# A change to a kernel

A Trainium2 kernel in Tile for eight cores. Each change is traced through the code before it is run; then its result is given, and at the end why.

## The inputs

From the reference program:

~~~python
kernel_name = 'mk_cond_seq_d2_seqx_r2_2882f8'
~~~

The reference program's inputs, by name, type and shape, before any split over the cores:

~~~text
x: bfloat16 [2, 2048, 512]
cond_1024: bfloat16 [2, 512]
L0_cond_w_scale: bfloat16 [512, 512]
L0_cond_w_offset: bfloat16 [512, 512]
L0_cond_wq: bfloat16 [512, 512]
L0_cond_wk: bfloat16 [512, 512]
L0_cond_wv: bfloat16 [512, 512]
L0_cond_wo: bfloat16 [512, 512]
L0_cond_mlp_ln_scale: bfloat16 [512]
L0_cond_w1: bfloat16 [512, 2048]
L0_cond_w2: bfloat16 [2048, 512]
L1_cond_attention_weights: bfloat16 [512, 16]
L1_cond_temperature: bfloat16 [1, 1, 16]
L1_cond_values: bfloat16 [512, 16, 64]
L1_cond_operator: bfloat16 [1024, 512]
L1_cond_ff1: bfloat16 [1024, 512]
L1_cond_ff1_bias: bfloat16 [1, 1, 512]
L1_cond_ff2: bfloat16 [512, 512]
L1_cond_ff2_bias: bfloat16 [1, 1, 512]
L1_cond_ln_gamma: bfloat16 [512]
L1_cond_ln_beta: bfloat16 [512]
~~~

## The kernel

This version passes the check below. Parts that the changes do not touch are left out, as marked.

~~~python
import numpy as np
import concourse.bass as bass
from concourse import mybir
dt = mybir.dt
F32, F16, BF16, I32 = dt.float32, dt.float16, dt.bfloat16, dt.int32
AF = mybir.ActivationFunctionType
ALU = mybir.AluOpType
AX = mybir.AxisListType
PSUM = bass.MemoryType.PSUM
GROUPS = [list(range(8))]
DELTA = 70.0
QSCALE = float(1.0 / np.sqrt(512.0))
GELU_C = float(np.sqrt(2.0 / np.pi))
def input_shard_spec():
    b = ("core_a",)
    h = ("core_b", "hbm")
    return {
        "x": (b, None, None),
        "cond_1024": (b, None),
        "L0_cond_wq": (None, h),
        "L0_cond_wk": (None, h),
        "L0_cond_wv": (None, h),
        "L1_cond_operator": (("core_a", "core_b", "hbm"), None),
    }
def _tables():
    f16 = np.float16
    inv = 10000.0 ** (-np.arange(0, 32, 2, dtype=np.float64) / 32)
    pos = (np.arange(4)[:, None, None] * 128 + np.arange(4)[None, :, None] * 512
           + np.arange(128)[None, None, :]).reshape(-1)
    grid = inv[:, None] * pos[None, :].astype(np.float64)
    cos = np.tile(np.repeat(np.cos(grid), 2, axis=0), (4, 1))
    sin = np.tile(np.repeat(np.sin(grid), 2, axis=0), (4, 1))
    cs = np.stack([cos, sin], axis=1).astype(f16)
    ident = np.eye(128, dtype=f16)
# ... lines 35 to 44 left out
    for h in range(16):
        sel[h, 64 * h:64 * h + 64] = 1.0
    percore = np.zeros((8, 128, 512 + 16), np.float32)
    for r in range(8):
        percore[r, :, :512] = (r % 4) * 512 + 1 + np.arange(512)
        for s in range(8):
            same = s // 4 == r // 4
            percore[r, :, 512 + s] = 1.0 if same and s < r else 0.0
            percore[r, :, 520 + s] = 0.0 if same else -3.0e38
    return cs, c16, sel, percore
class Window:
    def __init__(self, start, end, steps):
        self.start, self.end, self.steps, self.pos = start, end, steps, 0
    def emit(self, hs):
        n = len(self.steps)
        if hs >= self.end:
            due = n
        elif hs < self.start:
            due = 0
        else:
            due = min(n, int(np.ceil(n * (hs + 1 - self.start) / (self.end - self.start))))
        while self.pos < due:
            self.pos += 1
            self.steps[self.pos - 1]()
def kernel(tc, ins, outs):
    nc = tc.nc
    out = outs[0]
    V, S, G, T, SY = nc.vector, nc.scalar, nc.gpsimd, nc.tensor, nc.sync
    cs_t, c16, sel, percore = _tables()
    cs_d, c16_d = nc.inline_tensor(cs_t, "cs_t"), nc.inline_tensor(c16, "c16_t")
    sel_d, pc_d = nc.inline_tensor(sel, "sel_t"), nc.inline_tensor(percore, "pc_t")
    with (
        tc.sbuf_pool(name="w", bufs=1) as wp,
        tc.sbuf_pool(name="act", bufs=1) as ap,
        tc.sbuf_pool(name="tmp", bufs=2) as tp,
        tc.sbuf_pool(name="pt", bufs=3) as ptp,
        tc.tile_pool(name="ps_s", bufs=2, space=PSUM) as pss,
        tc.tile_pool(name="ps_y", bufs=1, space=PSUM) as psy,
        tc.tile_pool(name="ps_m", bufs=2, space=PSUM) as psm,
    ):
        def mps(dtype=F32):
            return psm.tile([128, 512], dtype, tag="m", name="m_ps")
        xr = ins["x"][0].rearrange("(r c p) d -> c p r d", r=4, c=4, p=128)
        xall = ap.tile([128, 4, 4, 512], BF16, name="xall", tag="xt")
        xt = [xall[:, tb] for tb in range(4)]
        for tb in range(4):
            SY.dma_start(out=xt[tb], in_=xr[tb])
        condT = wp.tile([128, 4], BF16, name="condT")
        S.dma_start(out=condT[:], in_=ins["cond_1024"][0].rearrange("(t p) -> p t", p=128))
        wso = wp.tile([128, 8, 512], BF16, name="wso", tag="wso")
        S.dma_start(out=wso[:, 0:4, :], in_=ins["L0_cond_w_scale"].rearrange("(t p) n -> p t n", p=128))
        S.dma_start(out=wso[:, 4:8, :], in_=ins["L0_cond_w_offset"].rearrange("(t p) n -> p t n", p=128))
        wqkv = wp.tile([128, 4, 384], BF16, name="wqkv", tag="wqkv")
        for i, n in enumerate(("k", "q", "v")):
            S.dma_start(out=wqkv[:, :, 128 * i:128 * i + 128],
                        in_=ins["L0_cond_w" + n].rearrange("(t p) n -> p t n", p=128))
        c16s = wp.tile([128, 1024], F16, name="c16s")
        G.dma_start(out=c16s[:], in_=c16_d[:])
        ident, rot, tri = c16s[:, 0:128], c16s[:, 128:256], c16s[:, 256:512]
        ind = c16s[0:4, 512:1024]
        css = wp.tile([128, 2, 2048], F16, name="css", tag="cs")
        for tb in range(4):
            G.dma_start(out=css[:, :, 512 * tb:512 * tb + 512], in_=cs_d[:, :, 512 * tb:512 * tb + 512])
        def loadw(ap_, shape, name, tag=None):
            t = wp.tile(shape, BF16, name=name, **({"tag": tag} if tag else {}))
            SY.dma_start(out=t[:], in_=ap_.rearrange("(t p) n -> p t n", p=128))
            return t
        def small_loads():
            d = {}
            pid = SY.partition_id()
            d["xo"] = ap.tile([128, 4, 512], BF16, name="xo")
            SY.dma_start(out=d["xo"][:], in_=ins["x"][0, bass.ds((pid % 4) * 512, 512), :]
                         .rearrange("(t p) d -> p t d", p=128))
            d["wo"] = loadw(ins["L0_cond_wo"], [128, 4, 512], "wo")
            d["w1"] = loadw(ins["L0_cond_w1"], [128, 4, 2048], "w1", "w1")
            d["w2"] = loadw(ins["L0_cond_w2"], [128, 16, 512], "w2", "w2")
            d["aw"] = loadw(ins["L1_cond_attention_weights"], [128, 4, 16], "aw")
            d["val"] = loadw(ins["L1_cond_values"].rearrange("d h k -> d (h k)"), [128, 4, 1024], "val", "cs")
            d["ff1"] = loadw(ins["L1_cond_ff1"], [128, 8, 512], "ff1", "wso")
            d["ff2"] = loadw(ins["L1_cond_ff2"], [128, 4, 512], "ff2")
            d["pcs"] = wp.tile([128, 528], F32, name="pcs")
            SY.dma_start(out=d["pcs"][:], in_=pc_d[bass.ds(pid, 1)].rearrange("a p f -> (a p) f"))
            d["sels"] = wp.tile([16, 1024], F16, name="sels")
            SY.dma_start(out=d["sels"][:], in_=sel_d[:])
            def colvec(ap1, n, name):
                t = wp.tile([128, n], BF16, name=name)
                SY.dma_start(out=t[:], in_=ap1.rearrange("(t p) -> p t", p=128))
                f = wp.tile([128, n], F32, name=name + "f")
                G.tensor_copy(out=f[:], in_=t[:])
                return f
            d["lnsc"] = colvec(ins["L0_cond_mlp_ln_scale"], 4, "lnsc")
            d["f1b"] = colvec(ins["L1_cond_ff1_bias"][0, 0], 4, "f1b")
            tmpb = wp.tile([16, 1], BF16, name="tmpb")
            SY.dma_start(out=tmpb[:], in_=ins["L1_cond_temperature"][0, 0].rearrange("(p o) -> p o", o=1))
            d["tempf"] = wp.tile([16, 1], F32, name="tempf")
            G.tensor_copy(out=d["tempf"][:], in_=tmpb[:])
            rows = wp.tile([128, 3, 512], BF16, name="rows", tag="wqkv")
            def rowvec(ap1, i):
                SY.dma_start(out=rows[:, i, :], in_=ap1.rearrange("(o n) -> o n", o=1).broadcast_to([128, 512]))
                return rows[:, i, :]
            d["f2b"] = rowvec(ins["L1_cond_ff2_bias"][0, 0], 0)
            d["gam"] = rowvec(ins["L1_cond_ln_gamma"], 1)
            d["bet"] = rowvec(ins["L1_cond_ln_beta"], 2)
            d["opT"] = wp.tile([128, 4, 128], BF16, name="opT")
            SY.dma_start_transpose(out=d["opT"][:], in_=ins["L1_cond_operator"][:, :])
            return d
        ones = wp.tile([128, 32], BF16, name="ones")
        V.memset(ones[:], 1.0)
        eps6 = wp.tile([128, 1], F32, name="eps6")
        V.memset(eps6[:], 1e-6)
        kp = ap.tile([128, 2, 2048], F16, name="kp", tag="kp")
        for hh in range(2):
            G.memset(kp[64 * hh + 32:64 * hh + 33, :, :], 1.0)
        qp = [ap.tile([128, 2, 512], F16, name=f"qp{j}", tag=f"qp{j}") for j in range(4)]
        ysend = [ap.tile([128, 8, 128], F16, name=f"ysend{j}") for j in range(2)] * 2
        yrecv = [ap.tile([128, 8, 128], F16, name=f"yrecv{j}") for j in range(4)]
        k16 = ap.tile([128, 2048], F16, name="k16")
        q16 = ap.tile([128, 2048], F16, name="q16")
        v16 = ap.tile([128, 16, 128], BF16, name="v16")
        def rsqrt_newton(dst, var, n, eps, its=2):
            v = tp.tile([128, n], F32, name="nw_v")
            i = tp.tile([128, n], I32, name="nw_i")
            a = tp.tile([128, n], F32, name="nw_a")
            V.tensor_scalar(v[:], var, eps, None, op0=ALU.add)
            V.tensor_single_scalar(i[:], v[:].bitcast(I32), 1, op=ALU.logical_shift_right)
            V.tensor_scalar(dst.bitcast(I32), i[:], -1, 1597463007, op0=ALU.mult, op1=ALU.add)
            for _ in range(its):
                V.tensor_tensor(out=a[:], in0=dst, in1=dst, op=ALU.mult)
                V.tensor_tensor(out=a[:], in0=a[:], in1=v[:], op=ALU.mult)
                V.tensor_scalar(a[:], a[:], -0.5, 1.5, op0=ALU.mult, op1=ALU.add)
                V.tensor_tensor(out=dst, in0=dst, in1=a[:], op=ALU.mult)
        xn, xnT = {}, {}
        def ln_dve_stats(tb):
            st = tp.tile([128, 4, 6], F32, name="st")
            mv = tp.tile([128, 4, 2], F32, name="mv")
            rstd = tp.tile([128, 4], F32, name="rstd")
            def stat(t):
                V.bn_stats(out=st[:, t, :], in_=xt[tb][:, t, :])
                V.bn_aggr(out=mv[:, t, :], in_=st[:, t, :])
            def fin():
                rsqrt_newton(rstd[:], mv[:, :, 1], 4, 1e-5)
                xn[tb] = tp.tile([128, 4, 512], F16, name="xn", tag="g4")
            def apply(t):
                V.tensor_scalar(xn[tb][:, t, :], xt[tb][:, t, :], mv[:, t, 0:1], rstd[:, t:t + 1],
                                op0=ALU.subtract, op1=ALU.mult)
            return ([lambda t=t: stat(t) for t in range(4)] + [fin]
                    + [lambda t=t: apply(t) for t in range(4)])
        def ln_act_stats(tb):
            sx = tp.tile([128, 4], F32, name="sx")
            sxx = tp.tile([128, 4], F32, name="sxx")
            mean = tp.tile([128, 4], F32, name="mean")
            m2 = tp.tile([128, 4], F32, name="m2")
            var = tp.tile([128, 4], F32, name="var")
            rstd = tp.tile([128, 4], F32, name="rstd")
            nmr = tp.tile([128, 4], F32, name="nmr")
            for t in range(4):
                junk = tp.tile([128, 512], BF16, name="junk", tag="h2")
                S.activation(junk[:], xt[tb][:, t, :], AF.Copy, accum_out=sx[:, t:t + 1])
                S.activation(junk[:], xt[tb][:, t, :], AF.Square, accum_out=sxx[:, t:t + 1])
            V.tensor_scalar(mean[:], sx[:], 1.0 / 512, None, op0=ALU.mult)
            V.tensor_tensor(out=m2[:], in0=mean[:], in1=mean[:], op=ALU.mult)
            V.scalar_tensor_tensor(out=var[:], in0=sxx[:], scalar=1.0 / 512, in1=m2[:], op0=ALU.mult, op1=ALU.subtract)
            rsqrt_newton(rstd[:], var[:], 4, 1e-5)
            V.scalar_tensor_tensor(out=nmr[:], in0=mean[:], scalar=-1.0, in1=rstd[:], op0=ALU.mult, op1=ALU.mult)
            xn[tb] = tp.tile([128, 4, 512], F16, name="xn", tag="g4")
            for t in range(4):
                S.activation(xn[tb][:, t, :], xt[tb][:, t, :], AF.Identity, scale=rstd[:, t:t + 1], bias=nmr[:, t:t + 1])
        def xbar(tb):
            xnT[tb] = tp.tile([128, 4, 512], F16, name="xnT")
            for t in range(4):
                SY.dma_start_transpose(out=xnT[tb][:, :, 128 * t:128 * t + 128], in_=xn[tb][:, t, :])
        for f in ln_dve_stats(0):
            f()
        xnT[0] = tp.tile([128, 4, 512], F16, name="xnT")
        for d in range(4):
            tps = mps(F16)
            for t in range(4):
                T.transpose(tps[:, 128 * t:128 * t + 128], xn[0][:, t, 128 * d:128 * d + 128], ident)
            if d % 2:
                V.tensor_copy(out=xnT[0][:, d, :], in_=tps[:])
            else:
                S.copy(xnT[0][:, d, :], tps[:])
        so_ps = mps()
        for i in range(2):
            for m in range(4):
                for k in range(4):
                    T.matmul(so_ps[:, 4 * i + m:4 * i + m + 1], lhsT=wso[:, 4 * i + k, 128 * m:128 * m + 128],
                             rhs=condT[:, k:k + 1], start=(k == 0), stop=(k == 3))
        so = wp.tile([128, 8], F32, name="so")
        V.tensor_copy(out=so[:], in_=so_ps[:, 0:8])
        off16 = wp.tile([128, 4, 1], F16, name="off16")
        V.tensor_copy(out=off16[:, :, 0], in_=so_ps[:, 4:8])
        w16 = wp.tile([128, 4, 384], F16, name="w16")
# ... lines 238 to 244 left out
        for k in range(4):
            T.matmul(ob_ps[:, 0:128], lhsT=off16[:, k, :].broadcast_to([128, 128]), rhs=wqkv[:, k, 256:384],
                     start=(k == 0), stop=(k == 3))
        ob = wp.tile([128, 2], F32, name="ob")
        V.tensor_copy(out=ob[:, 0:1], in_=ob_ps[:, 128:129])
        V.tensor_scalar(ob[:, 1:2], ob_ps[:, 129:130], QSCALE, None, op0=ALU.mult)
        obv = wp.tile([128, 128], F32, name="obv")
        V.tensor_copy(out=obv[:], in_=ob_ps[:, 0:128])
        def qkv(tb, early=False):
            blk = slice(512 * tb, 512 * tb + 512)
            raw = {}
            st = []
            def proj(i):
                ps = mps()
                for k in range(4):
                    T.matmul(ps[:], lhsT=w16[:, k, 128 * i:128 * i + 128], rhs=xnT[tb][:, k, :],
                             start=(k == 0), stop=(k == 3))
                raw[i] = tp.tile([128, 512], F16, name="raw", tag="u0")
                if early:
                    S.activation(raw[i][:], ps[:], AF.Identity, scale=QSCALE if i else 1.0, bias=ob[:, i:i + 1])
                else:
                    V.tensor_scalar(raw[i][:], ps[:], QSCALE if i else 1.0, ob[:, i:i + 1], op0=ALU.mult, op1=ALU.add)
            def rope(i):
                ps = mps()
                T.matmul(ps[:], lhsT=rot, rhs=raw[i][:], start=True, stop=True)
                t1 = tp.tile([128, 512], F16, name="t1", tag="u1")
                t2 = tp.tile([128, 512], F16, name="t2", tag="u2")
                (V if early else G).tensor_tensor(out=t1[:], in0=raw[i][:], in1=css[:, 0, blk], op=ALU.mult)
                V.tensor_tensor(out=t2[:], in0=ps[:], in1=css[:, 1, blk], op=ALU.mult)
                dst = q16 if i else k16
                V.tensor_tensor(out=dst[:, blk], in0=t1[:], in1=t2[:], op=ALU.add)
            def pad(i, h):
                hh, p = h % 2, h // 2
                if i:
                    G.tensor_copy(out=qp[tb][64 * hh:64 * hh + 32, p, :], in_=q16[32 * h:32 * h + 32, blk])
                else:
                    G.tensor_copy(out=kp[64 * hh:64 * hh + 32, p, blk], in_=k16[32 * h:32 * h + 32, blk])
            vps = {}
            def vproj(t0):
                if t0 == 0:
                    vps[0] = mps()
                for t in (t0, t0 + 1):
                    for k in range(4):
                        T.matmul(vps[0][:, 128 * t:128 * t + 128], lhsT=xnT[tb][:, k, 128 * t:128 * t + 128],
                                 rhs=w16[:, k, 256:384], start=(k == 0), stop=(k == 3))
            def vout():
                V.tensor_tensor(out=v16[:, 4 * tb:4 * tb + 4, :], in0=vps[0][:].rearrange("p (a b) -> p a b", a=4),
                                in1=obv[:].rearrange("p (o b) -> p o b", o=1).broadcast_to([128, 4, 128]), op=ALU.add)
            st = [lambda: proj(0), lambda: proj(1), lambda: rope(0), lambda: rope(1)]
            st += [lambda h=h: pad(0, h) for h in range(4)]
            st += [lambda: vproj(0), lambda: vproj(2), vout]
            st += [lambda h=h: pad(1, h) for h in range(4)]
            return st
        def rowmax(j):
            mx = tp.tile([128, 4, 4], F32, name="mx")
            cn = tp.tile([128, 4, 4], F16, name="cn")
            def one(r, h):
                ps = mps()
                hs = slice(32 * h, 32 * h + 32)
                T.matmul(ps[:], lhsT=q16[hs, 512 * j + 128 * r:512 * j + 128 * r + 128], rhs=k16[hs, 0:512],
                         start=True, stop=True)
                V.reduce_max(mx[:, r, h:h + 1], ps[:], axis=AX.X)
            def fin():
                V.tensor_scalar(cn[:], mx[:], -1.0, -DELTA, op0=ALU.mult, op1=ALU.add)
                ps = mps()
                for r in range(4):
                    T.matmul(ps[0:4, 128 * r:128 * r + 128], lhsT=cn[:, r, :], rhs=ident, start=True, stop=True)
                crow = tp.tile([4, 512], F16, name="crow", tag="h2T")
                V.tensor_copy(out=crow[:], in_=ps[0:4, :])
                for h in range(4):
                    hh, p = h % 2, h // 2
                    SY.dma_start(out=qp[j][64 * hh + 32:64 * hh + 33, p, :], in_=crow[h:h + 1, :])
            return [lambda r=r, h=h: one(r, h) for r in range(4) for h in range(4)] + [fin]
        for f in qkv(0, early=True):
            f()
        ln_act_stats(1)
        xbar(1)
        for f in rowmax(0):
            f()
        pts, ysum = {}, {}
        def scores(j, kt, p):
            if p == 0:
                pts[j, kt] = ptp.tile([128, 4, 512], BF16, name="pt")
            ps = pss.tile([128, 1024], F32, tag="s", name="s_ps")
            for hh in range(2):
                T.matmul(ps[:, 512 * hh:512 * hh + 512], lhsT=kp[64 * hh:64 * hh + 33, p, 128 * kt:128 * kt + 128],
                         rhs=qp[j][64 * hh:64 * hh + 33, p, :], start=True, stop=True)
            S.activation(pts[j, kt][:, 2 * p:2 * p + 2, :].rearrange("p a b -> p (a b)"), ps[:], AF.Exp)
        def pv(j, kt, which):
            if kt == 0 and which == 0:
                ysum[j] = (psy.tile([128, 512], F32, name="y_ps"), psy.tile([128, 512], F32, name="z_ps"))
            acc = ysum[j][which]
            for h in range(4):
                T.matmul(acc[32 * h:32 * h + 32, :], lhsT=(ones[:] if which else v16[:, kt, 32 * h:32 * h + 32]),
                         rhs=pts[j, kt][:, h, :], start=(kt == 0), stop=(kt == 15), tile_position=(0, 32 * h))
        gb = (V.partition_id() // 4) * 4
        st_ = {}
        def send(j):
            y_ps, z_ps = ysum[j]
            rs = tp.tile([128, 512], F32, name="rs", tag="rs")
            V.reciprocal(out=rs[:], in_=z_ps[:])
            V.tensor_tensor(out=ysend[j][:, bass.ds(gb, 4), :], in0=y_ps[:].rearrange("p (a b) -> p a b", a=4),
                            in1=rs[:].rearrange("p (a b) -> p a b", a=4), op=ALU.mult)
            inc = cc.remote_dma_broadcast_einops(yrecv[j][:], ysend[j][:], remote_sem=cc.sems[j],
                                                 rearrange="R p S f -> S p R f")
            cc.wait_inc(cc.sems[j], inc, acquire=[yrecv[j][:]])
        x2 = ap.tile([128, 4, 512], F32, name="x2", tag="x2")
        x2b = ap.tile([128, 4, 512], BF16, name="x2b")
        x2T = ap.tile([128, 4, 512], BF16, name="x2T")
        att = ap.tile([16, 512], F32, name="att")
        def mlp(j, last):
            L = {}
            def s_wo():
                yT = tp.tile([128, 4, 128], F16, name="yT", tag="yT")
                V.tensor_copy(out=yT[:], in_=yrecv[j][:, bass.ds(gb, 4), :])
                ps = mps()
                for g in range(4):
                    T.matmul(ps[:], lhsT=yT[:, g, :], rhs=D["wo"][:, g, :], start=(g == 0), stop=(g == 3))
                L["x1"] = tp.tile([128, 512], F32, name="x1", tag="x1")
                V.tensor_tensor(out=L["x1"][:], in0=ps[:], in1=D["xo"][:, j, :], op=ALU.add)
            def s_ln():
                x1 = L["x1"]
                st2 = tp.tile([128, 6], F32, name="st2")
                mv2 = tp.tile([128, 2], F32, name="mv2")
                V.bn_stats(out=st2[:], in_=x1[:])
                V.bn_aggr(out=mv2[:], in_=st2[:])
                rstd2 = tp.tile([128, 1], F32, name="rstd2")
                rsqrt_newton(rstd2[:], mv2[:, 1:2], 1, 1e-5)
                L["h2"] = tp.tile([128, 512], F16, name="h2", tag="h2")
                V.tensor_scalar(L["h2"][:], x1[:], mv2[:, 0:1], rstd2[:], op0=ALU.subtract, op1=ALU.mult)
            def s_tr():
                tps = mps(F16)
                for d in range(4):
                    T.transpose(tps[:, 128 * d:128 * d + 128], L["h2"][:, 128 * d:128 * d + 128], ident)
                L["h2T"] = tp.tile([128, 4, 128], F16, name="h2T", tag="h2T")
                for d in range(4):
                    V.tensor_scalar(L["h2T"][:, d, :], tps[:, 128 * d:128 * d + 128], D["lnsc"][:, d:d + 1], None,
                                    op0=ALU.mult)
                L["gT"] = tp.tile([128, 16, 128], BF16, name="gT", tag="g4")
            def s_w1(f4, half):
                if half == 0:
                    L["u"] = mps()
                ps = L["u"]
                for f in (2 * half, 2 * half + 1):
                    for d in range(4):
                        T.matmul(ps[:, 128 * f:128 * f + 128],
                                 lhsT=D["w1"][:, d, 128 * (4 * f4 + f):128 * (4 * f4 + f) + 128],
                                 rhs=L["h2T"][:, d, :], start=(d == 0), stop=(d == 3))
                if half == 0:
                    return
                dst = L["gT"][:, 4 * f4:4 * f4 + 4, :].rearrange("p a b -> p (a b)")
                if last:
                    S.activation(dst, ps[:], AF.Gelu_apprx_tanh)
                    return
                ub = tp.tile([128, 512], F16, name="ub", tag="u0")
                sq = tp.tile([128, 512], F16, name="sq", tag="u1")
                th = tp.tile([128, 512], F16, name="th", tag="u2")
                V.tensor_copy(out=ub[:], in_=ps[:])
                V.tensor_tensor(out=sq[:], in0=ub[:], in1=ub[:], op=ALU.mult)
                V.tensor_scalar(sq[:], sq[:], 0.044715, 1.0, op0=ALU.mult, op1=ALU.add)
                V.tensor_tensor(out=sq[:], in0=sq[:], in1=ub[:], op=ALU.mult)
                S.activation(th[:], sq[:], AF.Tanh, scale=GELU_C)
                V.tensor_scalar(th[:], th[:], 1.0, None, op0=ALU.add)
                V.tensor_tensor(out=dst, in0=th[:], in1=ub[:], op=ALU.mult)
            def s_w2(f4):
                if f4 == 0:
                    L["o"] = mps()
                for f in range(4 * f4, 4 * f4 + 4):
                    T.matmul(L["o"][:], lhsT=L["gT"][:, f, :], rhs=D["w2"][:, f, :], start=(f == 0), stop=(f == 15))
            def s_x2():
                V.scalar_tensor_tensor(out=x2[:, j, :], in0=L["o"][:], scalar=1.0 if last else 0.5, in1=L["x1"][:],
                                       op0=ALU.mult, op1=ALU.add)
                (S.copy if last else G.tensor_copy)(x2b[:, j, :], x2[:, j, :])
            def s_x2t():
                tps = mps(BF16)
                for d in range(4):
                    T.transpose(tps[:, 128 * d:128 * d + 128], x2b[:, j, 128 * d:128 * d + 128], identb[:])
                V.tensor_copy(out=x2T[:, :, 128 * j:128 * j + 128], in_=tps[:].rearrange("p (a b) -> p a b", a=4))
            def s_cum():
                ps = mps()
                for d in range(4):
                    o = ps[:, 128 * d:128 * d + 128]
                    for i in range(j + 1):
                        T.matmul(o, lhsT=x2b[:, i, 128 * d:128 * d + 128],
                                 rhs=tri[:, 0:128] if i == j else tri[:, 128:256], start=(i == 0), stop=(i == j))
                L["cx"] = tp.tile([128, 4, 128], BF16, name="cx", tag="yT")
                cxf = L["cx"][:].rearrange("p a b -> p (a b)")
                (S.copy if last else V.tensor_copy)(cxf, ps[:])
            def s_val(m0):
                ps = mps()
                for m in range(4):
                    for d in range(4):
                        T.matmul(ps[:, 128 * m:128 * m + 128],
                                 lhsT=D["val"][:, d, 128 * (m0 + m):128 * (m0 + m) + 128],
                                 rhs=L["cx"][:, d, :], start=(d == 0), stop=(d == 3))
                dst = cum[m0 // 4][:, :, 128 * j:128 * j + 128]
                src = ps[:].rearrange("p (a b) -> p a b", a=4)
                if last and m0:
                    S.copy(dst, src)
                else:
                    V.tensor_copy(out=dst, in_=src)
            def s_att():
                ps = mps()
                for d in range(4):
                    T.matmul(ps[0:16, 0:128], lhsT=D["aw"][:, d, :], rhs=x2T[:, d, 128 * j:128 * j + 128],
                             start=(d == 0), stop=(d == 3))
                V.tensor_copy(out=att[:, 128 * j:128 * j + 128], in_=ps[0:16, 0:128])
            steps = [s_wo, s_ln, s_tr]
            for f4 in range(4):
                steps += [lambda f4=f4: s_w1(f4, 0), lambda f4=f4: s_w1(f4, 1)]
                if last and f4:
                    steps.append(lambda f4=f4: s_w2(f4 - 1))
            steps += [lambda: s_w2(3)] if last else [lambda f4=f4: s_w2(f4) for f4 in range(4)]
            steps += [s_x2, s_cum, s_x2t, lambda: s_val(0), lambda: s_val(4), s_att]
            return steps
        identb = wp.tile([128, 128], BF16, name="identb")
        G.tensor_copy(out=identb[:], in_=ident)
        cumt = ap.tile([128, 8, 512], F32, name="cumt", tag="xt")
        cum = [cumt[:, 0:4], cumt[:, 4:8]]
# ... lines 464 to 466 left out
        stats = ap.tile([128, 8, 16], F32, name="stats")
        wof = ap.tile([128, 8, 512], BF16, name="wof")
        wofm = tp.tile([128, 512], BF16, name="wofm", tag="u0")
        f1c = wp.tile([128, 4], F16, name="f1c")
        f1cT = wp.tile([4, 128], F16, name="f1cT")
        def fuse_w(part):
            ps = mps()
            if part == 0:
                for k in range(4):
                    T.matmul(ps[:], lhsT=D["opT"][:, k, :], rhs=D["ff1"][:, 4 + k, :], start=(k == 0), stop=(k == 3))
                V.tensor_copy(out=wofm[:], in_=ps[:])
            else:
                for m in range(4):
                    for k in range(4):
                        T.matmul(ps[:, m:m + 1], lhsT=D["ff1"][:, 4 + k, 128 * m:128 * m + 128],
                                 rhs=condT[:, k:k + 1], start=(k == 0), stop=(k == 3))
                V.tensor_tensor(out=f1c[:], in0=ps[:, 0:4], in1=D["f1b"][:], op=ALU.add)
                T.matmul(ps[0:4, 128:256], lhsT=f1c[:], rhs=ident, start=True, stop=True)
                V.tensor_copy(out=f1cT[:], in_=ps[0:4, 128:256])
        windows = [
            Window(0, 3, ln_dve_stats(2) + [lambda: xbar(2)]),
            Window(0, 6, qkv(1)),
            Window(4, 11, ln_dve_stats(3) + [lambda: xbar(3)]),
            Window(7, 14, qkv(2)),
            Window(15, 22, qkv(3)),
            Window(16, 28, rowmax(1)),
        ]
        for hs in range(128):
            j, kt, p = hs // 32, (hs % 32) // 2, hs % 2
            if hs == 14:
                D.update(small_loads())
            if hs == 24:
                coll = tc.collective(replica_groups=GROUPS, sems=6,
                                     shared_outs=[y[:] for y in yrecv] + [stats[:], wof[:]])
# ... lines 501 to 503 left out
                cc.wait_inc(cc.sems[5], inc, acquire=[wof[:]])
                fuse_w(1)
            scores(j, kt, p)
            if hs >= 2:
                n = (hs - 2 - p) // 2 if p == 0 else (hs - 3) // 2
                pv(n // 16, n % 16, p)
            if hs >= 32 and hs % 32 == 2:
                send(j - 1)
                windows.append(Window(hs + 8, 32 * (j + 1) + 2, mlp(j - 1, False)))
                if j < 3:
                    windows.append(Window(hs, hs + 12, rowmax(j + 1)))
            for w in windows:
                w.emit(hs)
        for which in range(2):
            pv(3, 15, which)
        send(3)
        for w in windows:
            w.emit(10 ** 6)
        for f in mlp(3, True):
            f()
        stat = ap.tile([128, 16], F32, name="stat")
        V.memset(stat[:], -3.0e38)
        for i in range(2):
            V.tensor_copy(out=stat[:, 4 * i:4 * i + 4], in_=cum[i][:, :, 511])
        V.reduce_max(stat[0:16, 8:9], att[:], axis=AX.X)
        inc = cc.remote_dma_broadcast_einops(stats[:], stat[:], remote_sem=cc.sems[4], repeat="R p f -> S p R f")
        cc.wait_inc(cc.sems[4], inc, acquire=[stats[:]])
        coll.__exit__(None, None, None)
        fps = [pss.tile([128, 1024], F32, tag="s", name="f_ps") for _ in range(2)]
        for t in range(4):
# ... lines 534 to 539 left out
        x2f = ap.tile([128, 4, 512], F32, name="x2f", tag="kp")
        G.tensor_tensor(out=x2f[:], in0=x2[:],
                        in1=D["f2b"].rearrange("p (o f) -> p o f", o=1).broadcast_to([128, 4, 512]), op=ALU.add)
        pcs = D["pcs"]
        pm = ap.tile([128, 8, 8], F32, name="pm")
        V.tensor_tensor(out=pm[:], in0=stats[:, :, 0:8].rearrange("p r d -> p d r"),
                        in1=pcs[:, 512:520].rearrange("p (o r) -> p o r", o=1).broadcast_to([128, 8, 8]), op=ALU.mult)
        pref = ap.tile([128, 8], F32, name="pref")
        V.reduce_sum(pref[:], pm[:], axis=AX.X)
        gm8 = ap.tile([16, 8], F32, name="gm8")
        V.tensor_tensor(out=gm8[:], in0=stats[0:16, :, 8], in1=pcs[0:16, 520:528], op=ALU.add)
        gm = ap.tile([16, 1], F32, name="gm")
        V.reduce_max(gm[:], gm8[:], axis=AX.X)
        nb = ap.tile([16, 1], F32, name="nb")
        V.scalar_tensor_tensor(out=nb[:], in0=gm[:], scalar=-1.0, in1=D["tempf"][:], op0=ALU.mult, op1=ALU.mult)
        e = ap.tile([16, 512], F32, name="e", tag="qp0")
        S.activation(e[:], att[:], AF.Exp, scale=D["tempf"][:], bias=nb[:])
        den = ap.tile([16, 512], F32, name="den", tag="qp1")
        rat = ap.tile([16, 512], BF16, name="rat", tag="qp2")
        def ratio(c):
            V.tensor_tensor(out=den[:, c], in0=e[:, c], in1=pcs[0:16, c], op=ALU.mult)
            V.tensor_scalar(den[:, c], den[:, c], 1e-30, None, op0=ALU.add)
            V.reciprocal(out=den[:, c], in_=den[:, c])
            V.tensor_tensor(out=rat[:, c], in0=e[:, c], in1=den[:, c], op=ALU.mult)
        ov = out.rearrange("b (r t p) d -> p (b r) t d", r=4, t=4, p=128)
        fall2 = [wp.tile([128, 2, 8, 512], BF16, name=f"fall{i}", tag=f"w{i + 1}") for i in range(2)]
        falls = [fall2[t // 2][:, t % 2] for t in range(4)]
        with tc.collective(replica_groups=GROUPS, sems=4, shared_outs=[f[:] for f in fall2]) as c2:
            for t in range(4):
# ... lines 569 to 573 left out
                ao = tp.tile([128, 8, 128], BF16, name="ao", tag="x1")
# ... lines 575 to 583 left out
                rT = tp.tile([128, 4, 128], BF16, name="rT", tag="u0")
# ... lines 585 to 589 left out
                ps = psy.tile([128, 512], F32, name="o_ps", tag=("y_ps" if t % 2 else "z_ps"))
                for k in range(4):
                    T.matmul(ps[:], lhsT=rT[:, k, :], rhs=D["ff2"][:, k, :], start=(k == 0), stop=(k == 3))
                res = tp.tile([128, 512], F32, name="res", tag="rs")
                V.tensor_tensor(out=res[:], in0=ps[:], in1=x2f[:, t, :], op=ALU.add)
                st3 = tp.tile([128, 6], F32, name="st3")
                mv3 = tp.tile([128, 2], F32, name="mv3")
                V.bn_stats(out=st3[:], in_=res[:])
                V.bn_aggr(out=mv3[:], in_=st3[:])
                rstd3 = tp.tile([128, 1], F32, name="rstd3")
                S.activation(rstd3[:], mv3[:, 1:2], AF.Sqrt, bias=eps6[:])
                V.reciprocal(out=rstd3[:], in_=rstd3[:])
                V.scalar_tensor_tensor(out=res[:], in0=res[:], scalar=mv3[:, 0:1], in1=D["gam"],
                                       op0=ALU.subtract, op1=ALU.mult)
                fin = tp.tile([128, 512], BF16, name="fin", tag="u1")
                V.scalar_tensor_tensor(out=fin[:], in0=res[:], scalar=rstd3[:], in1=D["bet"], op0=ALU.mult, op1=ALU.add)
                inc = c2.remote_dma_broadcast_einops(falls[t], fin[:], remote_sem=c2.sems[t], repeat="R p f -> S p R f")
                c2.wait_inc(c2.sems[t], inc, acquire=[falls[t]])
                SY.dma_start(out=ov[:, 0:4, t, :], in_=falls[t][:, 0:4, :])
                S.dma_start(out=ov[:, 4:8, t, :], in_=falls[t][:, 4:8, :])
~~~

## The check

Each version is built for the chip and then run in the instruction-level simulator with its race detector on. The run must end, and the outputs must be finite and agree with the reference within bounds. A version can fail by a data race, a semaphore race, a deadlock, NaN or inf, wrong values, a read of memory that it has not written, or a refusal by the build. The simulator fills memory that was never written with NaN and refuses most reads of bytes that still belong to an earlier tile. Tile gives a tile its slot at its first write; tiles of one tag take their slots in the order in which the code first writes them, while other ready work may be reordered; a deadlock over slots is found when the kernel is built. The race detector takes semaphore waits and drains, with what follows from them, as order. Queue order serves between TensorE's matmuls and transposes, except in the row-tile case below; on another engine it does not order a compute instruction's write after an earlier compute instruction's read, whatever the distance. It also counts as data races, when nothing orders them, two engines on one PSUM bank and 32-partition quadrant, reads included; two matmuls from different row tiles of one tiling mode into one bank and quadrant; and two Pool instructions in which different Q7 cores both read or both write the same 16 partitions, the cores being counted from each operand's start partition. A wait on an engine's compute instruction covers its earlier compute instructions. Most reads of SBUF or PSUM bytes last written under another tensor's name are refused, padding included.

## Change 1, to the kernel above

~~~diff
--- before.py
+++ after.py
@@ -8,6 +8,7 @@
 AX = mybir.AxisListType
 PSUM = bass.MemoryType.PSUM
 GROUPS = [list(range(8))]
+ET = mybir.EngineType
 DELTA = 70.0
 QSCALE = float(1.0 / np.sqrt(512.0))
 GELU_C = float(np.sqrt(2.0 / np.pi))
@@ -52,20 +53,18 @@
             percore[r, :, 512 + s] = 1.0 if same and s < r else 0.0
             percore[r, :, 520 + s] = 0.0 if same else -3.0e38
     return cs, c16, sel, percore
-class Window:
-    def __init__(self, start, end, steps):
-        self.start, self.end, self.steps, self.pos = start, end, steps, 0
-    def emit(self, hs):
-        n = len(self.steps)
-        if hs >= self.end:
-            due = n
-        elif hs < self.start:
-            due = 0
-        else:
-            due = min(n, int(np.ceil(n * (hs + 1 - self.start) / (self.end - self.start))))
-        while self.pos < due:
-            self.pos += 1
-            self.steps[self.pos - 1]()
+class Timeline:
+    def __init__(self):
+        self.at = {}
+    def add(self, base, steps):
+        for off, f in steps:
+            self.at.setdefault(base + off, []).append(f)
+    def run(self, hs):
+        for f in self.at.pop(hs, []):
+            f()
+    def rest(self):
+        for hs in sorted(self.at):
+            self.run(hs)
 def kernel(tc, ins, outs):
     nc = tc.nc
     out = outs[0]
@@ -84,27 +83,31 @@
     ):
         def mps(dtype=F32):
             return psm.tile([128, 512], dtype, tag="m", name="m_ps")
+        order = tc.manual_schedule(engines={ET.PE, ET.Activation, ET.DVE, ET.SP})
+        order.__enter__()
         xr = ins["x"][0].rearrange("(r c p) d -> c p r d", r=4, c=4, p=128)
         xall = ap.tile([128, 4, 4, 512], BF16, name="xall", tag="xt")
         xt = [xall[:, tb] for tb in range(4)]
-        for tb in range(4):
-            SY.dma_start(out=xt[tb], in_=xr[tb])
+        SY.dma_start(out=xt[0], in_=xr[0])
+        wqkv = wp.tile([128, 4, 384], BF16, name="wqkv", tag="wqkv")
         condT = wp.tile([128, 4], BF16, name="condT")
+        wso = wp.tile([128, 8, 512], BF16, name="wso", tag="wso")
+        c16s = wp.tile([128, 1024], F16, name="c16s")
+        css = wp.tile([128, 2, 2048], F16, name="css", tag="cs")
         S.dma_start(out=condT[:], in_=ins["cond_1024"][0].rearrange("(t p) -> p t", p=128))
-        wso = wp.tile([128, 8, 512], BF16, name="wso", tag="wso")
-        S.dma_start(out=wso[:, 0:4, :], in_=ins["L0_cond_w_scale"].rearrange("(t p) n -> p t n", p=128))
-        S.dma_start(out=wso[:, 4:8, :], in_=ins["L0_cond_w_offset"].rearrange("(t p) n -> p t n", p=128))
-        wqkv = wp.tile([128, 4, 384], BF16, name="wqkv", tag="wqkv")
+        S.dma_start(out=c16s[:], in_=c16_d[:])
+        SY.dma_start(out=wso[:, 0:4, :], in_=ins["L0_cond_w_scale"].rearrange("(t p) n -> p t n", p=128))
         for i, n in enumerate(("k", "q", "v")):
             S.dma_start(out=wqkv[:, :, 128 * i:128 * i + 128],
                         in_=ins["L0_cond_w" + n].rearrange("(t p) n -> p t n", p=128))
-        c16s = wp.tile([128, 1024], F16, name="c16s")
-        G.dma_start(out=c16s[:], in_=c16_d[:])
+        SY.dma_start(out=wso[:, 4:8, :], in_=ins["L0_cond_w_offset"].rearrange("(t p) n -> p t n", p=128))
+        SY.dma_start(out=css[:, :, 0:512], in_=cs_d[:, :, 0:512])
+        for tb in range(1, 4):
+            SY.dma_start(out=xt[tb], in_=xr[tb])
+        for tb in range(1, 4):
+            SY.dma_start(out=css[:, :, 512 * tb:512 * tb + 512], in_=cs_d[:, :, 512 * tb:512 * tb + 512])
         ident, rot, tri = c16s[:, 0:128], c16s[:, 128:256], c16s[:, 256:512]
         ind = c16s[0:4, 512:1024]
-        css = wp.tile([128, 2, 2048], F16, name="css", tag="cs")
-        for tb in range(4):
-            G.dma_start(out=css[:, :, 512 * tb:512 * tb + 512], in_=cs_d[:, :, 512 * tb:512 * tb + 512])
         def loadw(ap_, shape, name, tag=None):
             t = wp.tile(shape, BF16, name=name, **({"tag": tag} if tag else {}))
             SY.dma_start(out=t[:], in_=ap_.rearrange("(t p) n -> p t n", p=128))
@@ -156,10 +159,11 @@
         for hh in range(2):
             G.memset(kp[64 * hh + 32:64 * hh + 33, :, :], 1.0)
         qp = [ap.tile([128, 2, 512], F16, name=f"qp{j}", tag=f"qp{j}") for j in range(4)]
+        for j in range(4):
+            for hh in range(2):
+                G.memset(qp[j][64 * hh + 32:64 * hh + 33, :, :], 0.0)
         ysend = [ap.tile([128, 8, 128], F16, name=f"ysend{j}") for j in range(2)] * 2
         yrecv = [ap.tile([128, 8, 128], F16, name=f"yrecv{j}") for j in range(4)]
-        k16 = ap.tile([128, 2048], F16, name="k16")
-        q16 = ap.tile([128, 2048], F16, name="q16")
         v16 = ap.tile([128, 16, 128], BF16, name="v16")
         def rsqrt_newton(dst, var, n, eps, its=2):
             v = tp.tile([128, n], F32, name="nw_v")
@@ -189,7 +193,7 @@
                                 op0=ALU.subtract, op1=ALU.mult)
             return ([lambda t=t: stat(t) for t in range(4)] + [fin]
                     + [lambda t=t: apply(t) for t in range(4)])
-        def ln_act_stats(tb):
+        def ln_act(tb):
             sx = tp.tile([128, 4], F32, name="sx")
             sxx = tp.tile([128, 4], F32, name="sxx")
             mean = tp.tile([128, 4], F32, name="mean")
@@ -197,33 +201,32 @@
             var = tp.tile([128, 4], F32, name="var")
             rstd = tp.tile([128, 4], F32, name="rstd")
             nmr = tp.tile([128, 4], F32, name="nmr")
-            for t in range(4):
+            def stat(t):
                 junk = tp.tile([128, 512], BF16, name="junk", tag="h2")
                 S.activation(junk[:], xt[tb][:, t, :], AF.Copy, accum_out=sx[:, t:t + 1])
                 S.activation(junk[:], xt[tb][:, t, :], AF.Square, accum_out=sxx[:, t:t + 1])
-            V.tensor_scalar(mean[:], sx[:], 1.0 / 512, None, op0=ALU.mult)
-            V.tensor_tensor(out=m2[:], in0=mean[:], in1=mean[:], op=ALU.mult)
-            V.scalar_tensor_tensor(out=var[:], in0=sxx[:], scalar=1.0 / 512, in1=m2[:], op0=ALU.mult, op1=ALU.subtract)
-            rsqrt_newton(rstd[:], var[:], 4, 1e-5)
-            V.scalar_tensor_tensor(out=nmr[:], in0=mean[:], scalar=-1.0, in1=rstd[:], op0=ALU.mult, op1=ALU.mult)
-            xn[tb] = tp.tile([128, 4, 512], F16, name="xn", tag="g4")
-            for t in range(4):
-                S.activation(xn[tb][:, t, :], xt[tb][:, t, :], AF.Identity, scale=rstd[:, t:t + 1], bias=nmr[:, t:t + 1])
+            def fin():
+                V.tensor_scalar(mean[:], sx[:], 1.0 / 512, None, op0=ALU.mult)
+                V.tensor_tensor(out=m2[:], in0=mean[:], in1=mean[:], op=ALU.mult)
+                V.scalar_tensor_tensor(out=var[:], in0=sxx[:], scalar=1.0 / 512, in1=m2[:],
+                                       op0=ALU.mult, op1=ALU.subtract)
+                rsqrt_newton(rstd[:], var[:], 4, 1e-5)
+                V.scalar_tensor_tensor(out=nmr[:], in0=mean[:], scalar=-1.0, in1=rstd[:], op0=ALU.mult, op1=ALU.mult)
+                xn[tb] = tp.tile([128, 4, 512], F16, name="xn", tag="g4")
+            def apply(t):
+                S.activation(xn[tb][:, t, :], xt[tb][:, t, :], AF.Identity, scale=rstd[:, t:t + 1],
+                             bias=nmr[:, t:t + 1])
+            return stat, fin, apply
         def xbar(tb):
             xnT[tb] = tp.tile([128, 4, 512], F16, name="xnT")
             for t in range(4):
                 SY.dma_start_transpose(out=xnT[tb][:, :, 128 * t:128 * t + 128], in_=xn[tb][:, t, :])
-        for f in ln_dve_stats(0):
+        l0 = ln_dve_stats(0)
+        for f in l0:
             f()
-        xnT[0] = tp.tile([128, 4, 512], F16, name="xnT")
-        for d in range(4):
-            tps = mps(F16)
-            for t in range(4):
-                T.transpose(tps[:, 128 * t:128 * t + 128], xn[0][:, t, 128 * d:128 * d + 128], ident)
-            if d % 2:
-                V.tensor_copy(out=xnT[0][:, d, :], in_=tps[:])
-            else:
-                S.copy(xnT[0][:, d, :], tps[:])
+        stat1, fin1, apply1 = ln_act(1)
+        stat1(0)
+        stat1(1)
         so_ps = mps()
         for i in range(2):
             for m in range(4):
@@ -250,6 +253,17 @@
         V.tensor_scalar(ob[:, 1:2], ob_ps[:, 129:130], QSCALE, None, op0=ALU.mult)
         obv = wp.tile([128, 128], F32, name="obv")
         V.tensor_copy(out=obv[:], in_=ob_ps[:, 0:128])
+        xnT[0] = tp.tile([128, 4, 512], F16, name="xnT")
+        for d in range(4):
+            tps = mps(F16)
+            for t in range(4):
+                T.transpose(tps[:, 128 * t:128 * t + 128], xn[0][:, t, 128 * d:128 * d + 128], ident)
+            if d % 2:
+                V.tensor_copy(out=xnT[0][:, d, :], in_=tps[:])
+            else:
+                S.copy(xnT[0][:, d, :], tps[:])
+        stat1(2)
+        stat1(3)
         def qkv(tb, early=False):
             blk = slice(512 * tb, 512 * tb + 512)
             raw = {}
@@ -271,14 +285,14 @@
                 t2 = tp.tile([128, 512], F16, name="t2", tag="u2")
                 (V if early else G).tensor_tensor(out=t1[:], in0=raw[i][:], in1=css[:, 0, blk], op=ALU.mult)
                 V.tensor_tensor(out=t2[:], in0=ps[:], in1=css[:, 1, blk], op=ALU.mult)
-                dst = q16 if i else k16
-                V.tensor_tensor(out=dst[:, blk], in0=t1[:], in1=t2[:], op=ALU.add)
+                raw[i] = tp.tile([128, 512], F16, name="kq", tag="kq")
+                V.tensor_tensor(out=raw[i][:], in0=t1[:], in1=t2[:], op=ALU.add)
             def pad(i, h):
                 hh, p = h % 2, h // 2
                 if i:
-                    G.tensor_copy(out=qp[tb][64 * hh:64 * hh + 32, p, :], in_=q16[32 * h:32 * h + 32, blk])
+                    G.tensor_copy(out=qp[tb][64 * hh:64 * hh + 32, p, :], in_=raw[i][32 * h:32 * h + 32, :])
                 else:
-                    G.tensor_copy(out=kp[64 * hh:64 * hh + 32, p, blk], in_=k16[32 * h:32 * h + 32, blk])
+                    G.tensor_copy(out=kp[64 * hh:64 * hh + 32, p, blk], in_=raw[i][32 * h:32 * h + 32, :])
             vps = {}
             def vproj(t0):
                 if t0 == 0:
@@ -290,19 +304,19 @@
             def vout():
                 V.tensor_tensor(out=v16[:, 4 * tb:4 * tb + 4, :], in0=vps[0][:].rearrange("p (a b) -> p a b", a=4),
                                 in1=obv[:].rearrange("p (o b) -> p o b", o=1).broadcast_to([128, 4, 128]), op=ALU.add)
-            st = [lambda: proj(0), lambda: proj(1), lambda: rope(0), lambda: rope(1)]
-            st += [lambda h=h: pad(0, h) for h in range(4)]
-            st += [lambda: vproj(0), lambda: vproj(2), vout]
-            st += [lambda h=h: pad(1, h) for h in range(4)]
-            return st
+            def pads(i):
+                for h in range(4):
+                    pad(i, h)
+            return [(0, lambda: proj(0)), (1, lambda: proj(1)), (2, lambda: rope(0)), (3, lambda: rope(1)),
+                    (3, lambda: pads(0)), (4, lambda: vproj(0)), (5, lambda: vproj(2)), (5, vout), (5, lambda: pads(1))]
         def rowmax(j):
             mx = tp.tile([128, 4, 4], F32, name="mx")
             cn = tp.tile([128, 4, 4], F16, name="cn")
             def one(r, h):
                 ps = mps()
-                hs = slice(32 * h, 32 * h + 32)
-                T.matmul(ps[:], lhsT=q16[hs, 512 * j + 128 * r:512 * j + 128 * r + 128], rhs=k16[hs, 0:512],
-                         start=True, stop=True)
+                hh, p = h % 2, h // 2
+                T.matmul(ps[:], lhsT=qp[j][64 * hh:64 * hh + 33, p, 128 * r:128 * r + 128],
+                         rhs=kp[64 * hh:64 * hh + 33, p, 0:512], start=True, stop=True)
                 V.reduce_max(mx[:, r, h:h + 1], ps[:], axis=AX.X)
             def fin():
                 V.tensor_scalar(cn[:], mx[:], -1.0, -DELTA, op0=ALU.mult, op1=ALU.add)
@@ -314,10 +328,12 @@
                 for h in range(4):
                     hh, p = h % 2, h // 2
                     SY.dma_start(out=qp[j][64 * hh + 32:64 * hh + 33, p, :], in_=crow[h:h + 1, :])
-            return [lambda r=r, h=h: one(r, h) for r in range(4) for h in range(4)] + [fin]
-        for f in qkv(0, early=True):
+            return [lambda r=r, h=h: one(r, h) for h in range(4) for r in range(4)] + [fin]
+        for _, f in qkv(0, early=True):
             f()
-        ln_act_stats(1)
+        fin1()
+        for t in range(4):
+            apply1(t)
         xbar(1)
         for f in rowmax(0):
             f()
@@ -396,16 +412,19 @@
                 if last:
                     S.activation(dst, ps[:], AF.Gelu_apprx_tanh)
                     return
-                ub = tp.tile([128, 512], F16, name="ub", tag="u0")
-                sq = tp.tile([128, 512], F16, name="sq", tag="u1")
-                th = tp.tile([128, 512], F16, name="th", tag="u2")
+                L["ub", f4] = ub = tp.tile([128, 512], F16, name="ub", tag=f"u{f4 % 3}")
+                L["sq", f4] = sq = tp.tile([128, 512], F16, name="sq", tag=f"v{f4 % 2}")
                 V.tensor_copy(out=ub[:], in_=ps[:])
                 V.tensor_tensor(out=sq[:], in0=ub[:], in1=ub[:], op=ALU.mult)
                 V.tensor_scalar(sq[:], sq[:], 0.044715, 1.0, op0=ALU.mult, op1=ALU.add)
                 V.tensor_tensor(out=sq[:], in0=sq[:], in1=ub[:], op=ALU.mult)
-                S.activation(th[:], sq[:], AF.Tanh, scale=GELU_C)
+            def s_tanh(f4):
+                S.activation(L["sq", f4][:], L["sq", f4][:], AF.Tanh, scale=GELU_C)
+            def s_gelu(f4):
+                th = L["sq", f4]
                 V.tensor_scalar(th[:], th[:], 1.0, None, op0=ALU.add)
-                V.tensor_tensor(out=dst, in0=th[:], in1=ub[:], op=ALU.mult)
+                V.tensor_tensor(out=L["gT"][:, 4 * f4:4 * f4 + 4, :].rearrange("p a b -> p (a b)"), in0=th[:],
+                                in1=L["ub", f4][:], op=ALU.mult)
             def s_w2(f4):
                 if f4 == 0:
                     L["o"] = mps()
@@ -449,14 +468,19 @@
                     T.matmul(ps[0:16, 0:128], lhsT=D["aw"][:, d, :], rhs=x2T[:, d, 128 * j:128 * j + 128],
                              start=(d == 0), stop=(d == 3))
                 V.tensor_copy(out=att[:, 128 * j:128 * j + 128], in_=ps[0:16, 0:128])
-            steps = [s_wo, s_ln, s_tr]
+            def s_w1f(f4):
+                s_w1(f4, 0)
+                s_w1(f4, 1)
+            tail = [s_x2, s_cum, s_x2t, lambda: s_val(0), lambda: s_val(4), s_att]
+            if last:
+                steps = [s_wo, s_ln, s_tr] + [lambda f4=f4: s_w1f(f4) for f4 in range(4)]
+                steps += [lambda f4=f4: s_w2(f4) for f4 in range(4)] + tail
+                return list(enumerate(steps))
+            steps = [(0, s_wo), (1, s_ln), (5, s_tr)]
             for f4 in range(4):
-                steps += [lambda f4=f4: s_w1(f4, 0), lambda f4=f4: s_w1(f4, 1)]
-                if last and f4:
-                    steps.append(lambda f4=f4: s_w2(f4 - 1))
-            steps += [lambda: s_w2(3)] if last else [lambda f4=f4: s_w2(f4) for f4 in range(4)]
-            steps += [s_x2, s_cum, s_x2t, lambda: s_val(0), lambda: s_val(4), s_att]
-            return steps
+                steps += [(7 + f4, lambda f4=f4: s_w1f(f4)), (10 + f4, lambda f4=f4: s_tanh(f4)),
+                          (11 + f4, lambda f4=f4: s_gelu(f4)), (13 + f4, lambda f4=f4: s_w2(f4))]
+            return steps + list(zip((17, 19, 20, 21, 22, 23), tail))
         identb = wp.tile([128, 128], BF16, name="identb")
         G.tensor_copy(out=identb[:], in_=ident)
         cumt = ap.tile([128, 8, 512], F32, name="cumt", tag="xt")
@@ -483,17 +507,17 @@
                 V.tensor_tensor(out=f1c[:], in0=ps[:, 0:4], in1=D["f1b"][:], op=ALU.add)
                 T.matmul(ps[0:4, 128:256], lhsT=f1c[:], rhs=ident, start=True, stop=True)
                 V.tensor_copy(out=f1cT[:], in_=ps[0:4, 128:256])
-        windows = [
-            Window(0, 3, ln_dve_stats(2) + [lambda: xbar(2)]),
-            Window(0, 6, qkv(1)),
-            Window(4, 11, ln_dve_stats(3) + [lambda: xbar(3)]),
-            Window(7, 14, qkv(2)),
-            Window(15, 22, qkv(3)),
-            Window(16, 28, rowmax(1)),
-        ]
+        line = Timeline()
+        line.add(0, qkv(1))
+        l2, l3 = ln_dve_stats(2), ln_dve_stats(3)
+        line.add(0, [(i // 2, f) for i, f in enumerate(l2)] + [(4, lambda: xbar(2))])
+        line.add(5, [(i // 2, f) for i, f in enumerate(l3)] + [(4, lambda: xbar(3))])
+        line.add(8, qkv(2))
+        line.add(15, qkv(3))
+        line.add(16, [(i, f) for i, f in enumerate(rowmax(1))])
         for hs in range(128):
             j, kt, p = hs // 32, (hs % 32) // 2, hs % 2
-            if hs == 14:
+            if hs == 12:
                 D.update(small_loads())
             if hs == 24:
                 coll = tc.collective(replica_groups=GROUPS, sems=6,
@@ -504,22 +528,21 @@
                 cc.wait_inc(cc.sems[5], inc, acquire=[wof[:]])
                 fuse_w(1)
             scores(j, kt, p)
-            if hs >= 2:
-                n = (hs - 2 - p) // 2 if p == 0 else (hs - 3) // 2
-                pv(n // 16, n % 16, p)
+            if hs >= 2 and p == 0:
+                n = hs // 2 - 1
+                pv(n // 16, n % 16, 0)
+                pv(n // 16, n % 16, 1)
             if hs >= 32 and hs % 32 == 2:
                 send(j - 1)
-                windows.append(Window(hs + 8, 32 * (j + 1) + 2, mlp(j - 1, False)))
+                line.add(hs + 8, mlp(j - 1, False))
                 if j < 3:
-                    windows.append(Window(hs, hs + 12, rowmax(j + 1)))
-            for w in windows:
-                w.emit(hs)
+                    line.add(hs, [(i // 2, f) for i, f in enumerate(rowmax(j + 1))])
+            line.run(hs)
         for which in range(2):
             pv(3, 15, which)
         send(3)
-        for w in windows:
-            w.emit(10 ** 6)
-        for f in mlp(3, True):
+        line.rest()
+        for _, f in mlp(3, True):
             f()
         stat = ap.tile([128, 16], F32, name="stat")
         V.memset(stat[:], -3.0e38)
@@ -607,3 +630,4 @@
                 c2.wait_inc(c2.sems[t], inc, acquire=[falls[t]])
                 SY.dma_start(out=ov[:, 0:4, t, :], in_=falls[t][:, 0:4, :])
                 S.dma_start(out=ov[:, 4:8, t, :], in_=falls[t][:, 4:8, :])
+        order.__exit__(None, None, None)
~~~

### Trace

1. Hunks in order.
   - `ET` is added. `Timeline` replaces `Window`, so steps sit at explicit half-step numbers.
   - `tc.manual_schedule` fixes the order on PE, Activation, DVE and SP. The loads of `xt`, `wso`, `wqkv`, `c16s` and `css` move to SP and ACT queues.
   - `qp[j]` rows 32 and 96 get a memset to 0.0. `k16` and `q16` go.
   - `ln_act_stats` is split into `stat`, `fin`, `apply`. The transposes of `xn[0]` move after `obv`.
   - `rope` writes a new tile, tag `kq`, [128, 512] F16. `pad` reads it. `qkv` returns (offset, step) pairs.
   - `rowmax` reads `qp[j]` and `kp` with K = 33, h as the outer loop.
   - `mlp`: `ub` on tags u0 to u2, `sq` on new tags v0 and v1, tanh and gelu are separate steps.
   - The half-step loop: loads at 12, both `pv` at even steps, `line.run(hs)` last.

2. Startup. Is anything read before its write? `xt[0]`, `wso`, `wqkv`, `c16s` and `css` are each loaded in the text before their readers, under the same names. `sx` and `sxx` columns 0 to 3 come from `stat1(0)` to `stat1(3)`, all before `fin1()`. `so_ps` no longer follows the transposes, but takes its own "m" slot. Lines 238 to 244 are left out and are not guessed at. Nothing printed fails.

3. New tag `kq`, 2 slots of 1024 bytes per partition. In `qkv`, `rope(0)` at offset 2 writes k, `rope(1)` at 3 writes q, `pads(0)` at 3 and `pads(1)` at 5 read them. `raw[i]` is rebound before its last `in1` use only as an output; `t1` read the old `raw[i]` and the rotation matmul too. The next `qkv` writes k at its offset 2, after the earlier pads. Closed by the two slots. Space: `k16` and `q16` release 8192 bytes; `kq` takes 2048, `v0` and `v1` take 4096. Total falls.

4. `xnT` and `xn`, 2 slots each. `xnT[2]` at hs 4 takes the slot of `xnT[0]`, done before the loop; `xnT[3]` at 5 + 4 = 9 takes that of `xnT[1]`, last read by `vproj(2)` at hs 5. `xn[2]` is first applied at hs 2 (index 5 // 2), `xn[3]` at hs 7, with `xn[1]` consumed by `xbar(1)`. No cycle.

5. PSUM tag "m", 2 slots. `vps[0]` of `qkv(3)` lives from 19 to 20 while `rowmax(1)` uses the other slot, one tile at a time. `L["o"]` lives from mlp offset 13 to 17; `s_w1f` is complete by offset 10, and `rowmax(j + 1)` ends at offset 8 from the send. Never three at once.

6. `psy` has one slot per tag. At hs 34, `pv(1, 0, 0)` stands before `send(0)`, so fixed PE order waits for DVE to read `y_ps`. Does DVE wait on a later PE instruction first? `send(0)` needs `pv(0, 15, ·)`, issued at hs 32, and DVE work ahead of it belongs to hs 33 or earlier. PE resumes; no deadlock.

7. SP at hs 12. `val` (tag "cs") waits for `css`, last read by `rope(1)` of `qkv(3)` at 15 + 3 = 18. Nothing up to there needs a later SP transfer, since `xbar(3)` was at 9. Pool is outside the fixed order and ready work can run. This closes on the printed dependencies.

8. mlp tags. f4 = 0..3 give u0, u1, u2, u0 and v0, v1, v0, v1; at most two per tag are live. w1 at 7 + f4, tanh at 10 + f4, gelu at 11 + f4, w2 at 13 + f4 keep producers first. mlp(2) starts at 106 and ends at 129; `line.rest()` runs 128 and 129. Correct.

9. `rowmax` with K = 33. Row 32 of `kp` is 1.0 and row 32 of `qp[j]` is 0.0 by the new memset, so the product adds 0. The row tiles at 0 and 64 write rotating "m" tiles, each freed by its `reduce_max`; no shared bank at once. The DMA of `crow` comes later in the text, a tracked write after read. For `rowmax(0)` all of this precedes the loop.

10. When does each `rowmax` finish, against the first `scores` of its j?
   - `rowmax` returns 16 `one` steps plus `fin`, 17 entries, indices 0 to 16.
   - `rowmax(2)`: added at 34 with `i // 2`, `fin` at 34 + 8 = 42, first use at 64. `rowmax(3)`: 74 against 96. Both good.
   - `rowmax(1)`: `line.add(16, [(i, f) for i, f in enumerate(rowmax(1))])` puts `fin` at 16 + 16 = 32.
   - At hs = 32, j = 1, kt = 0, p = 0. The loop body calls `scores(j, kt, p)` first and `line.run(hs)` last. So `scores(1, 0, 0)` reads `qp[1][64 * hh:64 * hh + 33, 0, :]` before `fin` writes rows 32 and 96.
   - The old code had `Window(16, 28, rowmax(1))`, complete at hs 27 or 28.

11. What does that read return? The rows hold 0.0 from the new memset, so it is neither an unwritten read nor a race: dependencies follow the text, the DMA is ordered after the matmul. The row is meant to hold `-mx - DELTA`. Hence for heads 0 and 1 of block 1, key tile 0, `AF.Exp` is taken of the bare score, while the other 15 tiles use exp(s - m - 70). hs = 33 (p = 1) follows `fin` and is right.

12. Consequence. The unshifted tile is larger than its siblings by e^(m + 70). If any score passes about 88, exp is inf in fp32 and in the BF16 `pt` tile; `z_ps` becomes inf, its reciprocal 0, and `y_ps` times 0 is NaN. If scores stay small, the softmax of those heads collapses onto 128 of 2048 keys and is finite but wrong. The scale of the inputs is not printed. The kernel spends 64 matmuls and reductions on row maxima and adds a margin of 70 above the first block's maximum, which points to scores spread beyond exp's plain range.

13. Weighing. The misplaced `fin` is certain on every schedule, since PE order is fixed and the dependency follows the text. The other places closed. The forecast is a failure by overflow to inf and then NaN; finite wrong values stand second, if the scores are modest.

Verdict before the run: it produces NaN or inf (chance of passing: 8 in 100).

### Result

The version produced NaN or inf.

~~~text
concourse.bass_interp.WorkerFailure: Worker process crashed during simulation: 1 (exit code 1), 2 (exit code 1), 3 (exit code 1), 4 (exit code 1), 5 (exit code 1), 6 (exit code 1), 7 (exit code 1), 8 (exit code 1)
Worker 1 raised bass_rust.NonfiniteError: dt.float32@s_ps_1086_set:[[1024, 128], [1, 1024]]_acted has 2249 nonfinite elements, 1.715850830078125%
(The other workers' errors are in this exception's `raised`, and on stderr.)
~~~

## Trying a fix

Step 10 found it: `fin` of `rowmax(1)` lands at 32, after `scores(1, 0, 0)`. That fits the message: 2249 of 128 x 1024 elements, 1.7158 percent, of an `s_ps` tile are nonfinite once its `AF.Exp` has acted, which is step 12's overflow.

~~~diff
--- before.py
+++ after.py
@@ -515,5 +515,5 @@
         line.add(8, qkv(2))
         line.add(15, qkv(3))
-        line.add(16, [(i, f) for i, f in enumerate(rowmax(1))])
+        line.add(12, [(i, f) for i, f in enumerate(rowmax(1))])
         for hs in range(128):
             j, kt, p = hs // 32, (hs % 32) // 2, hs % 2
~~~

`fin` moves to 12 + 16 = 28, four half-steps before `scores(1, 0, 0)`; its operands `qp[1]` and `kp[..., 0:512]` are complete after 5. The sixteen steps now also overlap `vproj` of `qkv(2)` at 12 and 13, with one `vps` tile and one `rowmax` tile in the two "m" slots. No space is added. The remaining risk is a later fault, in the mlp timeline or the left-out lines, that the stop at this overflow hid. Chance of passing: 83 in 100.

The patched version passed the check.

The pass confirms the late `fin`: moving `rowmax(1)` alone clears the overflow (the patched version was not run on a chip). It cures the fault, since `scores(1, 0, 0)` now reads the `crow` values, and no part of the change is given up. The seventeen entries keep one half-step each, from 12 to 28. `rowmax(2)` and `rowmax(3)` end at 42 and 74, before 64 and 96, so no other base needs mending.

## Why change 1 failed

Dependencies follow the order in which the code writes the accesses: a reader emitted before a producer takes the earlier contents, here the new 0.0 memset, and the later `crow` DMA is ordered after it. `Window(16, 28, rowmax(1))` had protected the read by finishing at 27. The message does not name j, but `scores(1, 0, 0)` is the only `scores` call on `qp[1]` that stood before `fin` and that the patch places after it. A chip would read the same unshifted operand; that was not run.

The trace in hindsight. The forecast was right. Steps 10 and 11 decided it, and they hold.

Step 10 leaves one number open, "complete at hs 27 or 28": at hs 27 the old window gives ceil(17 × 12 / 12) = 17 of 17, so it is 27. Two side remarks are false without bearing on the verdict. Step 1 says that the loads of `xt` and `wqkv` move to the SP and ACT queues, but they were there already; only `wso`, `c16s` and `css` change queue. Step 3 speaks of an `in1` use of `raw[i]`, but `raw[i]` is read only as `rhs`, as `in0` and as `in_`.

Step 12 left the size of the scores open and inferred it from the row maxima and the margin; the message settles that some overflow. The NaN chain it drew through `z_ps` was not reached, because the run stopped at the activation's output. The patched version moves only the `rowmax(1)` base and passes, which supports the closures of the other steps for the simulator's check.

To carry over. When a windowed schedule becomes explicit offsets, add base and last offset for each producer and compare with its first reader, checking which of the two is emitted first within that step. A new placeholder memset hides a late producer from the check for unwritten reads: the reader gets the placeholder.
